# A change to a kernel

A Trainium2 kernel in raw Bass. Each change is traced through the code before it is run; then its result is given, and at the end why.

## The inputs

From the reference program:

~~~python
kernel_name = 'mk_xattn_ffn_d1_seqx_r8_828e6c'
~~~

The reference program's inputs, by name, type and shape:

~~~text
x: float32 [64, 128, 128]
ctx_768: float32 [64, 77, 96]
L0_xattn_q_w: float32 [128, 128]
L0_xattn_q_b: float32 [128]
L0_xattn_kv_w: float32 [96, 256]
L0_xattn_kv_b: float32 [256]
L0_xattn_proj_w: float32 [128, 128]
L0_xattn_proj_b: float32 [128]
L0_ffn_gamma: float32 [128]
L0_ffn_beta: float32 [128]
L0_ffn_router_w: float32 [8, 128]
L0_ffn_W1: float32 [8, 128, 512]
L0_ffn_W2: float32 [8, 512, 128]
~~~

## The kernel

This version passes the check below. Parts that the changes do not touch are left out, as marked.

~~~python
from contextlib import ExitStack
import concourse.bass as bass
from concourse import mybir
F = mybir.dt.float32
R = mybir.dt.float32r
U32 = mybir.dt.uint32
ALU = mybir.AluOpType
ACT = mybir.ActivationFunctionType
AX = mybir.AxisListType
NB, S, D = 64, 128, 128
CS, CD = 77, 96
H, HD = 16, 8
E, FF = 8, 512
NC = NB // 4
TC = 4 * S
KC = 4 * CS
SCALE = float(HD) ** -0.5
EPS = 1e-5
TEMP = 1.5
class Queue:
    def __init__(self, sems):
        self.items, self.sems, self.seen = [], sems, {}
    def wait(self, name, value):
        if value > self.seen.get(name, 0):
            self.seen[name] = value
            self.items.append((name, value))
    def do(self, fn, sem=None, n=1):
        self.items.append((fn, sem, n))
        if sem is not None:
            self.sems.count[sem] = self.sems.count.get(sem, 0) + n
    def emit(self, eng):
        for it in self.items:
            if isinstance(it[0], str):
                eng.wait_ge(self.sems[it[0]], it[1])
            else:
                ins = it[0](eng)
                if it[1] is not None:
                    ins.then_inc(self.sems[it[1]], it[2])
class Sems:
    def __init__(self, nc, ctx):
        self.nc, self.ctx, self.count, self.made = nc, ctx, {}, {}
    def __getitem__(self, name):
        if name not in self.made:
            self.made[name] = self.ctx.enter_context(self.nc.semaphore("s_" + name))
        return self.made[name]
class Banks:
    def __init__(self, name, tiles):
        self.name, self.tiles, self.n = name, tiles, 0
    def take(self, q):
        k = self.n
        self.n += 1
        slot, use = k % len(self.tiles), k // len(self.tiles)
        q.wait(f"{self.name}{slot}", use)
        return self.tiles[slot], f"{self.name}{slot}"
class InOrder(Banks):
    def take(self, q):
        k = self.n
        self.n += 1
        q.wait(self.name, k - len(self.tiles) + 1)
        return self.tiles[k % len(self.tiles)], self.name
def xattn_moe(nc, x, ctx_in, qw, qb, kw, kb, vw, vb, pw, pb, gam, bet, rwT, W1, W2, ident, sel, one24, iota, out):
    st = ExitStack()
    with st:
        sems = Sems(nc, st)
        pe, act, dve, pool, sp = (Queue(sems) for _ in range(5))
        def sbt(ctx, name, shape, dt=F):
            return ctx.enter_context(nc.sbuf_tensor(name, shape, dt))
        xres = nc.dram_tensor("xres", (NC, 128, 512), F, kind="Internal").ap()
        wsc = nc.dram_tensor("wsc", (NC, 32, 128), F, kind="Internal").ap()
        xnT = sbt(st, "xnT", [128, NC * TC])
        idf = sbt(st, "idf", [128, 128])
        sa = ExitStack()
        nm_ = [0]
        def A(shape, dt=F, n=1):
            nm_[0] += 1
            ts = [sbt(sa, f"a{nm_[0]}_{i}", shape, dt) for i in range(n)]
            return ts[0] if n == 1 else ts
        selr = A([128, 16, 128], R)
        qwh, qwl, rwh, rwl = (A([128, 128], R) for _ in range(4))
        kwh, kwl = (A([CD, 128], R) for _ in range(2))
        vwf = A([CD, 128])
        pwf = A([128, 128])
        vbb = A([CS, 128])
        pbb = A([128, 128])
        cols = A([128, 8])
        iot = A([128, 4, 8])
        nhalf = A([128, 4])
        xin = A([128, 4, 128], F, 4)
        cin = A([CS, 4, CD], F, 3)
        xh = A([128, 4, 128], F, 2)
        xTh = A([128, TC], R)
        xTl = A([128, TC], R)
        cf = A([CD, KC], F, 2)
        ch, cl = A([CD, KC], R), A([CD, KC], R)
        qf = A([128, TC])
        qh, ql = A([128, TC], R), A([128, TC], R)
        kf = A([128, KC])
        kh, kl = A([128, KC], R), A([128, KC], R)
        qc = A([128, 4, 4, S], R, 2)
        kc = A([128, 4, 4, CS], R, 2)
# ... lines 101 to 103 left out
        P = A([CS, 4 * S], F, 4)
# ... lines 105 to 107 left out
        rd = A([128, 16], F, 2)
        on = A([128, 128], F, 2)
        oT = A([128, 128], F, 2)
        x1 = A([128, 4, 128], F, 3)
        hh = A([128, 4, 128], F, 2)
        zz = A([128, 4, 128], F, 2)
        xr = A([128, 4, 128], F, 2)
        stg, wst = zz, hh[0]
        bst = A([128, 3, 4, 6])
        mv = A([128, 3, 4, 2], F, 2)
        rs = A([128, 3, 4], F, 2)
        ve = A([128, 3, 4], F, 2)
        ng = A([128, 3, 4], F, 2)
        zh, zl = A([128, TC], R), A([128, TC], R)
        lg = A([8, TC])
        sm = A([128, 4, 4, 8], F, 2)
        s4 = A([128, 3, 4], F, 2)
        m8 = A([128, 4, 8], F, 2)
        i8 = A([128, 4, 8], U32, 2)
        if8 = A([128, 4, 8], F, 2)
        wd = A([128, 4, 8], F, 2)
        wts = A([32, 128], F, 2)
        pa = ExitStack()
        def pt(ctx, name, n):
            return [ctx.enter_context(nc.psum_tensor(f"{name}{i}", [128, 512], F)) for i in range(n)]
        misc, bS, bT = Banks("misc", pt(pa, "pm", 3)), Banks("bS", pt(pa, "ps", 2)), Banks("bT", pt(pa, "pt", 2))
        bO = Banks("bO", pt(pa, "po", 1))
        def load(dst, src, sem):
            sp.do(lambda e: e.dma_start(dst, src), sem, 16)
        load(idf[:, :], ident, "ld_id")
        for t, (dst, src) in enumerate(((wst[:, 0, :], qw), (wst[0:CD, 1, :], kw), (wst[:, 2, 0:8], rwT), (vwf[:, :], vw),
                                        (pwf[:, :], pw), (vbb[:, :], vb), (pbb[:, :], pb), (cols[:, 0:1], qb),
                                        (cols[:, 1:2], kb), (cols[:, 2:3], gam), (cols[:, 3:4], bet),
                                        (cols[:, 4:5], one24), (iot[:, :, :], iota))):
            load(dst, src, "ld_w")
        n_ldw = sems.count["ld_w"]
        dve.do(lambda e: e.memset(bO.tiles[0][:, :], 0.0), "c_o")
        dve.do(lambda e: e.memset(nhalf[:, :], -0.5), "c_nh")
        for i in range(2):
# ... lines 147 to 153 left out
        dve.do(lambda e: e.memset(rwl[:, :].bitcast(F), 0.0), "c_rw")
        dve.wait("ld_w", n_ldw)
        dve.wait("c_rw", 2)
        dve.do(lambda e: e.tensor_scalar(cols[:, 0:1], cols[:, 0:1], SCALE, None, ALU.mult), "c_qb")
        for hi, src, k in ((qwh[:, :], wst[:, 0, :], "qw"), (kwh[:, :], wst[0:CD, 1, :], "kw"), (rwh[:, 0:8], wst[:, 2, 0:8], "rw")):
            dve.do(lambda e, hi=hi, src=src: e.tensor_copy(hi, src), "c_hi")
        dve.wait("c_hi", 3)
        for hi, lo, src in ((qwh[:, :], qwl[:, :], wst[:, 0, :]), (kwh[:, :], kwl[:, :], wst[0:CD, 1, :]),
                            (rwh[:, 0:8], rwl[:, 0:8], wst[:, 2, 0:8])):
            dve.do(lambda e, hi=hi, lo=lo, src=src: e.tensor_tensor(lo, src, hi.bitcast(F), ALU.subtract), "c_lo")
        for g in range(4):
            if g >= 2:
                sp.wait("c_sel", g - 1)
            load(stg[g % 2][:, :, :], sel[:, 4 * g:4 * g + 4, :], f"ld_sel{g % 2}")
            act.wait(f"ld_sel{g % 2}", 16 * (g // 2 + 1))
            act.do(lambda e, g=g: e.copy(selr[:, 4 * g:4 * g + 4, :], stg[g % 2][:, :, :]), "c_sel")
        done = {}
        def LX(c):
            if c >= 4:
                sp.wait(*done[("x1", 4 * (c - 4) + 3)])
            load(xin[c % 4][:, :, :], x[4 * c:4 * c + 4].rearrange("b n d -> n b d"), f"lx{c % 4}")
            if c >= 3:
                sp.wait("cT", c - 2)
            load(cin[c % 3][:, :, :], ctx_in[4 * c:4 * c + 4].rearrange("b m d -> m b d"), f"lc{c % 3}")
        def norm_stats(c, k, src):
            b = c % 2
            def stats(*i4):
                if c >= 1:
                    dve.wait(f"mv{k}", 4 * c)
                for i in i4:
                    dve.do(lambda e, i=i: e.bn_stats(bst[:, k, i, :], src[:, i, :]), f"bst{k}")
            def aggr():
                dve.wait(f"bst{k}", 4 * c + 4)
                if c >= 2:
                    dve.wait(f"rs{k}", c - 1)
                    dve.wait(f"nm_{k}", c - 1)
                for i in range(4):
                    dve.do(lambda e, i=i: e.bn_aggr(mv[b][:, k, i, :], bst[:, k, i, :]), f"mv{k}")
                pool.wait("c_nh", 1)
                pool.wait(f"mv{k}", 4 * c + 4)
                pool.do(lambda e: e.tensor_scalar(ve[b][:, k, :], mv[b][:, k, :, 1], EPS, None, ALU.add), f"ve{k}")
                pool.do(lambda e: e.tensor_scalar(ng[b][:, k, :], mv[b][:, k, :, 0], -1.0, None, ALU.mult), f"nm_{k}")
                pool.wait(f"ve{k}", c + 1)
                pool.do(lambda e: e.tensor_tensor(rs[b][:, k, :], ve[b][:, k, :], nhalf[:, :], ALU.pow), f"rs{k}")
            return [lambda: stats(0, 1), lambda: stats(2, 3), aggr]
        def norm_apply(c, k, dst, src, sem):
            b = c % 2
            pool.wait(f"rs{k}", c + 1)
            for i in range(4):
                pool.do(lambda e, i=i: e.tensor_scalar(dst[:, i, :], src[:, i, :], ng[b][:, k, i:i + 1], rs[b][:, k, i:i + 1],
                                                       ALU.add, ALU.mult), sem)
        def XH(c):
            if c >= 2:
                pool.wait("xT", c - 1)
            pool.wait(f"lx{c % 4}", 16 * (c // 4 + 1))
            norm_apply(c, 0, xh[c % 2], xin[c % 4], "xh")
        def XP(c):
            pool.wait("ld_w", n_ldw)
            pool.wait("xh", 4 * c + 4)
            for i in range(4):
                pool.do(lambda e, i=i: e.tensor_tensor(xin[c % 4][:, i, :], xin[c % 4][:, i, :], pbb[:, :], ALU.add), "xp")
        def LN1(c):
            steps = norm_stats(c, 0, xin[c % 4])
            return [lambda: dve.wait(f"lx{c % 4}", 16 * (c // 4 + 1)) or steps[0]()] + steps[1:]
        def XH(c):
            if c >= 2:
                dve.wait("xT", c - 1)
            norm_apply(c, 0, xh[c % 2], xin[c % 4], "xh")
        def XP(c):
            pool.wait("ld_w", n_ldw)
            pool.wait("xh", 4 * c + 4)
            for i in range(4):
                pool.do(lambda e, i=i: e.tensor_tensor(xin[c % 4][:, i, :], xin[c % 4][:, i, :], pbb[:, :], ALU.add), "xp")
        def XT(c):
            pe.wait("ld_id", 16)
            pe.wait("xh", 4 * c + 4)
            t, s = misc.take(pe)
            for i in range(4):
                pe.do(lambda e, i=i: e.transpose(t[:, i * 128:(i + 1) * 128], xh[c % 2][:, i, :], idf[:, :]),
                      "xT" if i == 3 else None)
            act.wait("xT", c + 1)
            act.wait("q", c)
            act.do(lambda e: e.copy(xTh[:, :], t[:, :]), "xTh")
            dve.wait("xTh", c + 1)
            dve.do(lambda e: e.tensor_tensor(xTl[:, :], t[:, :], xTh[:, :].bitcast(F), ALU.subtract), s)
            done[("xTl", c)] = (s, sems.count[s])
        def three(pe, out, w, xs, sem):
            (wh, wl), (xh_, xl) = w, xs
            pe.do(lambda e: e.matmul(out, wl, xh_, start=True, stop=False))
            pe.do(lambda e: e.matmul(out, wh, xh_, start=False, stop=False))
            pe.do(lambda e: e.matmul(out, wh, xl, start=False, stop=True), sem)
        def QP(c):
            pe.wait("c_lo", 3)
            pe.wait(*done[("xTl", c)])
            t, s = misc.take(pe)
            three(pe, t[:, :], (qwh[:, :], qwl[:, :]), (xTh[:, :], xTl[:, :]), "q")
# ... lines 250 to 253 left out
            done[("qf", c)] = (s, sems.count[s])
        def QH(c):
            dve.wait(*done[("qf", c)])
            dve.wait("qc", 4 * c)
            dve.do(lambda e: e.tensor_copy(qh[:, :], qf[:, :]), "qh")
        def QL(c):
            dve.wait("qh", c + 1)
            dve.do(lambda e: e.tensor_tensor(ql[:, :], qf[:, :], qh[:, :].bitcast(F), ALU.subtract), "ql")
        def CT(c):
            pe.wait(f"lc{c % 3}", 16 * (c // 3 + 1))
            t, s = misc.take(pe)
            for i in range(4):
                pe.do(lambda e, i=i: e.transpose(t[0:CD, i * CS:(i + 1) * CS], cin[c % 3][:, i, :], idf[0:CS, 0:CS]),
                      "cT" if i == 3 else None)
            act.wait("cT", c + 1)
            if c >= 2:
                act.wait("v", c - 1)
            act.do(lambda e: e.copy(cf[c % 2][:, :], t[0:CD, 0:KC]), s)
            done[("cf", c)] = (s, sems.count[s])
# ... lines 273 to 276 left out
        def CL(c):
            dve.wait("ch", c + 1)
            dve.do(lambda e: e.tensor_tensor(cl[:, :], cf[c % 2][:, :], ch[:, :].bitcast(F), ALU.subtract), "cl")
# ... lines 280 to 287 left out
        def KH(c):
            dve.wait(*done[("kf", c)])
            dve.wait("kc", 4 * c)
            dve.do(lambda e: e.tensor_copy(kh[:, :], kf[:, :]), "kh")
        def KL(c):
            dve.wait("kh", c + 1)
            dve.do(lambda e: e.tensor_tensor(kl[:, :], kf[:, :], kh[:, :].bitcast(F), ALU.subtract), "kl")
        def QC(c, g):
# ... lines 296 to 300 left out
            q = act if g % 2 else dve
            q.wait("qc", 4 * c + g + 1)
            if c >= 2:
                q.wait("S", 16 * (c - 1))
# ... lines 305 to 311 left out
            done[("qc", c, g)] = (s, sems.count[s])
        def KCOMB(c, g):
# ... lines 314 to 317 left out
            pe.do(lambda e: e.matmul(t[:, 0:KC], selr[:, 12 + g, :], kl[:, :], start=False, stop=True), "kc")
            act.wait("kc", 4 * c + g + 1)
            if c >= 2:
                act.wait("T", 16 * (c - 1))
# ... lines 322 to 324 left out
                                          bias=cols[:, 4:5]), s)
            done[("kc", c, g)] = (s, sems.count[s])
        def VP(c):
            pe.wait("ld_w", n_ldw)
            t, s = misc.take(pe)
            for i in range(4):
                pe.do(lambda e, i=i: e.matmul(t[0:CS, i * 128:(i + 1) * 128], cf[c % 2][:, i * CS:(i + 1) * CS], vwf[:, :],
                                              start=True, stop=True), "v" if i == 3 else None)
            dve.wait("v", c + 1)
            dve.wait("c_v9", 2)
            if c >= 2:
                dve.wait("Og", 16 * (c - 1))
            for i in range(4):
                dve.do(lambda e, i=i: e.tensor_tensor(v9[c % 2][:, i * H:(i + 1) * H, 0:8],
                                                      t[0:CS, i * 128:(i + 1) * 128].rearrange("p (h d) -> p h d", h=H),
                                                      vbb[:, :].rearrange("p (h d) -> p h d", h=H), ALU.add),
                       s if i == 3 else "v9")
            done[("v", c)] = (s, sems.count[s])
        def KD(p):
            c, i, s = p // 2, 2 * (p % 2), p % 2
            for g in range(4):
                sp.wait(*done[("kc", c, g)])
            sp.wait("c_kd", 2)
            if p >= 2:
                sp.wait("S", 8 * (p - 1))
            for j in range(4):
                load(kd[s][32 * j:32 * j + 32, :, :, j, :].rearrange("p i g m -> p (i g) m").bitcast(F),
                     kc[c % 2][32 * j:32 * j + 32, i:i + 2, :, :].rearrange("p i g m -> p (i g) m").bitcast(F), f"kd{s}")
        def QD(p):
            c, i, s = p // 2, 2 * (p % 2), p % 2
            for g in range(4):
                sp.wait(*done[("qc", c, g)])
            sp.wait("c_qd", 2)
            if p >= 2:
                sp.wait("T", 8 * (p - 1))
            for j in range(4):
                load(qd[s][32 * j:32 * j + 32, :, :, j, :].rearrange("p i g m -> p (i g) m").bitcast(F),
                     qc[c % 2][32 * j:32 * j + 32, i:i + 2, :, :].rearrange("p i g m -> p (i g) m").bitcast(F), f"qd{s}")
        def SC(b, g):
            c, i, p = b // 4, b % 4, b // 2
            pe.wait(*done[("qc", c, g)])
            pe.wait(f"kd{p % 2}", 64 * (p // 2 + 1))
            t, f = bS.take(pe)
# ... lines 368 to 432 left out
            done[("on", b)] = (f, sems.count[f])
# ... lines 434 to 452 left out
            done[("x1", b)] = (f, sems.count[f])
        def N2(c):
            steps = norm_stats(c, 1, x1[c % 3])
            def first():
                for b in range(4 * c, 4 * c + 4):
                    dve.wait(*done[("x1", b)])
                steps[0]()
            def apply():
                pool.wait("c_lo", 3)
                if c >= 2:
                    pool.wait("xr", 4 * (c - 1))
                    pool.wait("bst2", 4 * (c - 1))
                norm_apply(c, 1, hh[c % 2], x1[c % 3], "hh")
            return [first] + steps[1:] + [None] * 5 + [apply]
        def XR(c):
            pool.wait("hh", 4 * c + 4)
            if c >= 2:
                pool.wait(f"sx{c % 2}", 16 * (c // 2))
            for i in range(4):
                pool.do(lambda e, i=i: e.tensor_tensor(xr[c % 2][:, i, :], x1[c % 3][:, i, :], hh[c % 2][:, i, :], ALU.add), "xr")
            sp.wait("xr", 4 * c + 4)
            load(xres[c], xr[c % 2][:, :, :].rearrange("p a b -> p (a b)"), f"sx{c % 2}")
        def N3(c):
            steps = norm_stats(c, 2, hh[c % 2])
            def apply():
                pool.wait("c_sel", 4)
                if c >= 2:
                    pool.wait("zT", c - 1)
                norm_apply(c, 2, zz[c % 2], hh[c % 2], "zz")
            return [lambda: dve.wait("hh", 4 * c + 4) or steps[0]()] + steps[1:] + [None] * 5 + [apply]
        def ZT(c):
            pe.wait("zz", 4 * c + 4)
            t, f = misc.take(pe)
            for i in range(4):
                pe.do(lambda e, i=i: e.transpose(t[:, i * 128:(i + 1) * 128], zz[c % 2][:, i, :], idf[:, :]),
                      "zT" if i == 3 else None)
            act.wait("zT", c + 1)
            act.do(lambda e: e.activation(xnT[:, c * TC:(c + 1) * TC], t[:, :], ACT.Identity, bias=cols[:, 3:4],
                                          scale=cols[:, 2:3]), f)
            done[("xn", c)] = (f, sems.count[f])
        def ZH(c):
            dve.wait(*done[("xn", c)])
            dve.wait("rt", c)
            dve.do(lambda e: e.tensor_copy(zh[:, :], xnT[:, c * TC:(c + 1) * TC]), "zh")
        def ZL(c):
            dve.wait("zh", c + 1)
            dve.do(lambda e: e.tensor_tensor(zl[:, :], xnT[:, c * TC:(c + 1) * TC], zh[:, :].bitcast(F), ALU.subtract), "zl")
        def RT(c):
            pe.wait("zl", c + 1)
            t, f = misc.take(pe)
            three(pe, t[:, :], (rwh[:, :], rwl[:, :]), (zh[:, :], zl[:, :]), "rt")
# ... lines 504 to 506 left out
            done[("lg", c)] = (f, sems.count[f])
        def LT(c):
            b = c % 2
            pe.wait(*done[("lg", c)])
            t, f = misc.take(pe)
            for i in range(4):
                pe.do(lambda e, i=i: e.transpose(t[:, i * 8:(i + 1) * 8], lg[:, i * 128:(i + 1) * 128], idf[0:8, 0:8]),
                      "lT" if i == 3 else None)
            v = t[:, 0:32].rearrange("p (i e) -> p i e", e=8)
            dve.wait("lT", c + 1)
            dve.do(lambda e: e.tensor_reduce(s4[b][:, 0, :], v, AX.X, ALU.max), "r1")
            done[("lgt", c)] = (v, f)
        def LS(c):
            b = c % 2
            v, f = done[("lgt", c)]
            dve.wait("r1", c + 1)
            dve.do(lambda e: e.tensor_tensor(sm[b][:, 0, :, :], v, s4[b][:, 0, :].unsqueeze(2).to_broadcast([128, 4, 8]),
                                             ALU.subtract), f)
            act.wait(f, sems.count[f])
            act.do(lambda e: e.activation(sm[b][:, 1, :, :], sm[b][:, 0, :, :], ACT.Exp, scale=1.0 / TEMP), "r2")
        def TOP(c):
            b = c % 2
            s_, r_ = sm[b], s4[b]
            def total():
                dve.wait("r2", c + 1)
                dve.do(lambda e: e.tensor_reduce(r_[:, 1, :], s_[:, 1, :, :], AX.X, ALU.add), "r3")
            def inverse():
                dve.wait("r3", c + 1)
                dve.do(lambda e: e.reciprocal(r_[:, 2, :], r_[:, 1, :]), "r4")
            def probs():
                dve.wait("r4", c + 1)
                dve.do(lambda e: e.tensor_tensor(s_[:, 2, :, :], s_[:, 1, :, :],
                                                 r_[:, 2, :].unsqueeze(2).to_broadcast([128, 4, 8]), ALU.mult), "r5")
            def sort(*i4):
                dve.wait("r5", c + 1)
                for i in i4:
                    dve.do(lambda e, i=i: e.max(m8[b][:, i, :], s_[:, 2, i, :]), "r6")
            def index(*i4):
                dve.wait("r6", 4 * c + 4)
                for i in i4:
                    dve.do(lambda e, i=i: e.max_index(i8[b][:, i, :], m8[b][:, i, :], s_[:, 2, i, :]), "r7")
            def floats():
                dve.wait("r7", 4 * c + 4)
                dve.do(lambda e: e.tensor_copy(if8[b][:, :, :], i8[b][:, :, :]), "r8")
            def equal():
                dve.wait("r8", c + 1)
                for k in range(2):
                    dve.do(lambda e, k=k: e.tensor_tensor(s_[:, 3 * k, :, :], iot[:, :, :],
                                                          if8[b][:, :, k].unsqueeze(2).to_broadcast([128, 4, 8]),
                                                          ALU.is_equal), "r9")
            def either():
                dve.wait("r9", 2 * c + 2)
                dve.do(lambda e: e.tensor_tensor(s_[:, 0, :, :], s_[:, 0, :, :], s_[:, 3, :, :], ALU.add), "r10")
            def weights():
                dve.wait("r10", c + 1)
                if c >= 2:
                    dve.wait("wT", c - 1)
                dve.do(lambda e: e.tensor_tensor(wd[b][:, :, :], s_[:, 0, :, :], s_[:, 2, :, :], ALU.mult), "wd")
            return [total, inverse, probs, lambda: sort(0, 1), lambda: sort(2, 3), lambda: index(0, 1), lambda: index(2, 3), floats, equal, either, weights]
        def WT(c):
            b = c % 2
            pe.wait("wd", c + 1)
            t, f = misc.take(pe)
            pe.do(lambda e: e.transpose(t[0:32, 0:128], wd[b][:, :, :].rearrange("p a b -> p (a b)"), idf[:, :]), "wT")
            act.wait("wT", c + 1)
            if c >= 2:
                act.wait(f"sw{b}", 16 * (c // 2))
            act.do(lambda e: e.copy(wts[b][:, :], t[0:32, 0:128]), f)
            sp.wait(f, sems.count[f])
            load(wsc[c], wts[b][:, :], f"sw{b}")
        def at(c, *fns):
            return [lambda fn=fn: fn(c) for fn in fns] if 0 <= c < NC else []
        def front(c0, i):
            c, n = c0 + 1, c0 + 2
            if i == 0:
                return at(c, CT, XH, CH, CL, XT, XP)
            if i == 1:
                return at(c, KP, QP, KH) + at(n, LX) + at(c, KL, QH, QL) + [None]
            two = lambda *gs: [(lambda g=g: KCOMB(c, g)) if k == "k" else (lambda g=g: QC(c, g)) for k, g in gs] if 0 <= c < NC else []
            if i == 2:
                return two(("k", 0), ("k", 1), ("k", 2), ("k", 3), ("q", 0), ("q", 1))
            return two(("q", 2), ("q", 3)) + at(c, VP) + (LN1(n) if 0 <= n < NC else [])
        def after(c):
            gap = lambda n: [None] * n
            return (N2(c) + gap(7) + N3(c) + at(c, XR) + gap(8) + at(c, ZT) + gap(3) + at(c, ZH, ZL) + gap(3) + at(c, RT)
                    + gap(4) + [lambda: LT(c) or LS(c)] + gap(3) + TOP(c) + gap(2) + at(c, WT))
        tail = []
        ok = lambda b: 0 <= b < NB
        for t in range(-8, NB + 15):
            c0, i = divmod(t, 4)
            if i == 1 and 0 <= c0 - 2 < NC:
                tail += after(c0 - 2)
            near = front(c0, i)
            steps = []
            if t % 2 == 1 and ok(t + 1):
                KD((t + 1) // 2)
# ... lines 603 to 636 left out
            for f_ in near[fed:]:
                if f_:
                    f_()
        for f_ in tail:
            if f_:
                f_()
        endA = {k: v for k, v in sems.count.items() if v}
        sa.close()
        pa.close()
        sb_, pb_ = ExitStack(), ExitStack()
        nb = [0]
        def Bt(shape, dt=F, n=1):
            nb[0] += 1
            ts = [sbt(sb_, f"b{nb[0]}_{i}", shape, dt) for i in range(n)]
            return ts[0] if n == 1 else ts
        w1h, w1l, w2h, w2l = (Bt([128, E, 512], R) for _ in range(4))
        wraw = Bt([128, 2, 512], F, 2)
        gh, gl = Bt([128, TC], R, 2), Bt([128, TC], R, 2)
        sf, sh, sl = Bt([128, TC], F, 3), Bt([128, TC], R, 6), Bt([128, TC], R, 6)
        wb = Bt([128, TC], F, 4)
        ty = Bt([128, TC], F, 2)
        acc = Bt([128, TC], F, 2)
        xo = Bt([128, TC], F, 2)
        oo = Bt([128, TC], F, 2)
        bH, bY, bF = Banks("bH", pt(pb_, "qh", 4)), InOrder("yw", pt(pb_, "qy", 2)), InOrder("oo", pt(pb_, "qf", 1))
        for q in (pe, act, dve, sp):
            for k, v in endA.items():
                q.wait(k, v)
        W2v = W2.rearrange("e (k p) d -> e p k d", p=128)
        def WL(e_):
            s = e_ % 2
            if e_ >= 2:
                sp.wait("wlo", 2 * (e_ - 1))
            load(wraw[s][:, 0, :], W1[e_], f"wr{s}")
            load(wraw[s][:, 1, :].rearrange("p (k d) -> p k d", k=4), W2v[e_], f"wr{s}")
        def WS(e_):
            s = e_ % 2
            dve.wait(f"wr{s}", 32 * (e_ // 2 + 1))
            for hi, k in ((w1h, 0), (w2h, 1)):
                dve.do(lambda e, hi=hi, k=k: e.tensor_copy(hi[:, e_, :], wraw[s][:, k, :]), "whi")
            dve.wait("whi", 2 * e_ + 2)
            for hi, lo, k in ((w1h, w1l, 0), (w2h, w2l, 1)):
                dve.do(lambda e, hi=hi, lo=lo, k=k: e.tensor_tensor(lo[:, e_, :], wraw[s][:, k, :], hi[:, e_, :].bitcast(F),
                                                                  ALU.subtract), "wlo")
        def GP(c):
            s = c % 2
            if c >= 2:
                dve.wait("M1", 32 * (c - 1))
            dve.do(lambda e: e.tensor_copy(gh[s][:, :], xnT[:, c * TC:(c + 1) * TC]), "gh")
            dve.wait("gh", c + 1)
            dve.do(lambda e: e.tensor_tensor(gl[s][:, :], xnT[:, c * TC:(c + 1) * TC], gh[s][:, :].bitcast(F), ALU.subtract), "gl")
        def WB(u):
            c, e_, s = u // E, u % E, u % 4
            if u >= 4:
                sp.wait("yw", u - 3)
            src = wsc[c].rearrange("(t e) n -> e t n", t=4)[e_].partition_broadcast(128)
            load(wb[s][:, :].rearrange("p (t n) -> p t n", t=4), src, f"wb{s}")
        def M1(u, f):
            c, e_, k = u // E, u % E, 4 * u + f
            pe.wait("wlo", 2 * min(u + 1, E))
            pe.wait("gl", c + 1)
            t, s = bH.take(pe)
            fs = slice(f * 128, (f + 1) * 128)
            three(pe, t[:, :], (w1h[:, e_, fs], w1l[:, e_, fs]), (gh[c % 2][:, :], gl[c % 2][:, :]), "M1")
            act.wait("M1", k + 1)
            if k >= 3:
                act.wait("sl", k - 2)
            act.do(lambda e: e.activation(sf[k % 3][:, :], t[:, :], ACT.Silu), "sf")
            if k >= 6:
                act.wait("M2", k - 5)
            act.do(lambda e: e.activation(sh[k % 6][:, :], t[:, :], ACT.Silu), s)
            dve.wait("sf", k + 1)
            dve.wait(s, sems.count[s])
            if k >= 6:
                dve.wait("M2", k - 5)
            dve.do(lambda e: e.tensor_tensor(sl[k % 6][:, :], sf[k % 3][:, :], sh[k % 6][:, :].bitcast(F), ALU.subtract), "sl")
        def M2(u, f):
            c, e_, k = u // E, u % E, 4 * u + f
            pe.wait("sl", k + 1)
            if f == 0:
                M2.t, _ = bY.take(pe)
            t = M2.t
            fs = slice(f * 128, (f + 1) * 128)
            pe.do(lambda e: e.matmul(t[:, :], w2l[:, e_, fs], sh[k % 6][:, :], start=(f == 0), stop=False))
            pe.do(lambda e: e.matmul(t[:, :], w2h[:, e_, fs], sh[k % 6][:, :], start=False, stop=False))
            pe.do(lambda e: e.matmul(t[:, :], w2h[:, e_, fs], sl[k % 6][:, :], start=False, stop=(f == 3)), "M2")
        def YW(u):
            c, e_, s = u // E, u % E, u % 4
            t = M2.t
            dve.wait("M2", 4 * u + 4)
            dve.wait(f"wb{s}", 16 * (u // 4 + 1))
            if e_ == 0:
                if c >= 2:
                    dve.wait("fT", c - 1)
                dve.do(lambda e: e.tensor_tensor(acc[c % 2][:, :], t[:, :], wb[s][:, :], ALU.mult), "yw")
            else:
                dve.do(lambda e: e.tensor_tensor(ty[u % 2][:, :], t[:, :], wb[s][:, :], ALU.mult), "yw")
            dve.wait("yw", u + 1)
            if e_:
                if e_ > 1:
                    dve.wait("ac", c * 7 + e_ - 1)
                dve.do(lambda e: e.tensor_tensor(acc[c % 2][:, :], acc[c % 2][:, :], ty[u % 2][:, :], ALU.add), "ac")
        def XO(c):
            s = c % 2
            if c >= 2:
                sp.wait("oo", c - 1)
            load(xo[s][:, :], xres[c], f"xo{s}")
        def FIN(c):
            s = c % 2
            pe.wait("ac", 7 * c + 7)
            t, f = bF.take(pe)
            for i in range(4):
                pe.do(lambda e, i=i: e.transpose(t[:, i * 128:(i + 1) * 128], acc[s][:, i * 128:(i + 1) * 128], idf[:, :]),
                      "fT" if i == 3 else None)
            dve.wait("fT", c + 1)
            dve.wait(f"xo{s}", 16 * (c // 2 + 1))
            if c >= 2:
                dve.wait(f"so{s}", 16 * (c // 2))
            dve.do(lambda e: e.tensor_tensor(oo[s][:, :], t[:, :], xo[s][:, :], ALU.add), "oo")
            sp.wait("oo", c + 1)
            load(out[4 * c:4 * c + 4].rearrange("b n d -> n b d"), oo[s][:, :].rearrange("p (b d) -> p b d", b=4), f"so{s}")
        WL(0)
        WL(1)
        WB(0)
        WB(1)
        GP(0)
        NU = NC * E
        LAG = 3
        for k in range(4 * NU + LAG + 1):
            u, f = divmod(k, 4)
            c, e_ = divmod(u, E)
            if u < NU:
                if f == 0:
                    if u < E:
                        WS(u)
                        if u + 2 < E:
                            WL(u + 2)
                    if u + 2 < NU:
                        WB(u + 2)
                    if e_ == 4:
                        XO(c)
                        if c + 1 < NC:
                            GP(c + 1)
                M1(u, f)
            k2 = k - LAG
            if 0 <= k2 < 4 * NU:
                u2, f2 = divmod(k2, 4)
                M2(u2, f2)
                if f2 == 3:
                    YW(u2)
            if k >= 4 * E and (k - 4 * E) % (4 * E) == 6:
                FIN((k - 4 * E) // (4 * E))
        FIN(NC - 1)
        for s in range(2):
            sp.wait(f"so{s}", 16 * (NC // 2))
            sp.wait(f"sx{s}", 16 * (NC // 2))
            sp.wait(f"sw{s}", 16 * (NC // 2))
        block = st.enter_context(nc.Block())
        @block.sync
        def _(e):
            sp.emit(e)
        @block.tensor
        def _(e):
            pe.emit(e)
        @block.scalar
        def _(e):
            act.emit(e)
        @block.vector
        def _(e):
            dve.emit(e)
        @block.gpsimd
        def _(e):
            pool.emit(e)
        pb_.close()
        sb_.close()
def _selectors():
    import numpy as np
    sel = np.zeros((128, 16, 128), np.float32)
    for kind, parts in enumerate(((0, 2), (1,), (0, 1), (2,))):
        for g in range(4):
            for j in range(4):
                for d in range(HD):
                    for p in parts:
                        sel[(4 * g + j) * HD + d, 4 * kind + g, 32 * j + 8 * p + d] = 1.0
    return sel
def kernel(**inputs):
# ... lines 823 to 828 left out
    one24 = np.zeros((128, 1), np.float32)
    one24[24] = 1.0
    iota = np.broadcast_to(np.arange(8, dtype=np.float32), (128, 4, 8))
# ... lines 832 to 842 left out
    for name, a in args:
        a = np.ascontiguousarray(a)
        arrays[f"in_{name}"] = a
        aps.append(nc.dram_tensor(f"in_{name}", a.shape, mybir.dt.from_np(a.dtype), kind="ExternalInput").ap())
    o = nc.dram_tensor("out_0", (NB, S, D), F, kind="ExternalOutput").ap()
# ... lines 848 to 851 left out
~~~

## The check

Each version is built for the chip and then run in the instruction-level simulator with its race detector on. The run must end, and the outputs must be finite and agree with the reference within bounds. A version can fail by a data race, a semaphore race, a deadlock, NaN or inf, wrong values, a read of memory that it has not written, or a refusal by the build. The simulator fills memory that was never written with NaN and refuses most reads of bytes that still belong to an earlier tile.

## Change 1, to the kernel above

~~~diff
--- before.py
+++ after.py
@@ -46,11 +46,14 @@
 class Banks:
     def __init__(self, name, tiles):
         self.name, self.tiles, self.n = name, tiles, 0
+        self.turn, self.uses = list(range(len(tiles))), [0] * len(tiles)
+    def free(self, q, slot):
+        q.wait(f"{self.name}{slot}", self.uses[slot])
     def take(self, q):
-        k = self.n
+        slot = self.turn[self.n % len(self.turn)]
         self.n += 1
-        slot, use = k % len(self.tiles), k // len(self.tiles)
-        q.wait(f"{self.name}{slot}", use)
+        self.free(q, slot)
+        self.uses[slot] += 1
         return self.tiles[slot], f"{self.name}{slot}"
 class InOrder(Banks):
     def take(self, q):
@@ -75,21 +78,45 @@
             nm_[0] += 1
             ts = [sbt(sa, f"a{nm_[0]}_{i}", shape, dt) for i in range(n)]
             return ts[0] if n == 1 else ts
-        selr = A([128, 16, 128], R)
-        qwh, qwl, rwh, rwl = (A([128, 128], R) for _ in range(4))
+        def K(shape, dt=F, n=1):
+            nm_[0] += 1
+            ts = [sbt(st, f"k{nm_[0]}_{i}", shape, dt) for i in range(n)]
+            return ts[0] if n == 1 else ts
+        selr = K([128, 16, 128], R)
+        rwh, rwl = (K([128, 128], R) for _ in range(2))
+        cols = K([128, 8])
+        iot = K([128, 4, 8])
+        nhalf = K([128, 4])
+        xh = K([128, 4, 128], F, 2)
+        xTh = K([128, TC], R)
+        xTl = K([128, TC], R)
+        x1 = K([128, 4, 128], F, 3)
+        hh = K([128, 4, 128], F, 2)
+        zz = K([128, 4, 128], F, 2)
+        xr = K([128, 4, 128], F, 2)
+        bst = K([128, 3, 4, 6])
+        mv = K([128, 3, 4, 2], F, 2)
+        rs = K([128, 3, 4], F, 2)
+        ve = K([128, 3, 4], F, 2)
+        ng = K([128, 3, 4], F, 2)
+        zh, zl = K([128, TC], R), K([128, TC], R)
+        lg = K([8, TC])
+        sm = K([128, 4, 4, 8], F, 2)
+        s4 = K([128, 3, 4], F, 2)
+        m8 = K([128, 4, 8], F, 2)
+        i8 = K([128, 4, 8], U32, 2)
+        if8 = K([128, 4, 8], F, 2)
+        wd = K([128, 4, 8], F, 2)
+        wts = K([32, 128], F, 2)
+        stg, wst = zz, hh[0]
+        qwh, qwl = (A([128, 128], R) for _ in range(2))
         kwh, kwl = (A([CD, 128], R) for _ in range(2))
         vwf = A([CD, 128])
         pwf = A([128, 128])
         vbb = A([CS, 128])
         pbb = A([128, 128])
-        cols = A([128, 8])
-        iot = A([128, 4, 8])
-        nhalf = A([128, 4])
         xin = A([128, 4, 128], F, 4)
         cin = A([CS, 4, CD], F, 3)
-        xh = A([128, 4, 128], F, 2)
-        xTh = A([128, TC], R)
-        xTl = A([128, TC], R)
         cf = A([CD, KC], F, 2)
         ch, cl = A([CD, KC], R), A([CD, KC], R)
         qf = A([128, TC])
@@ -108,39 +135,28 @@
         rd = A([128, 16], F, 2)
         on = A([128, 128], F, 2)
         oT = A([128, 128], F, 2)
-        x1 = A([128, 4, 128], F, 3)
-        hh = A([128, 4, 128], F, 2)
-        zz = A([128, 4, 128], F, 2)
-        xr = A([128, 4, 128], F, 2)
-        stg, wst = zz, hh[0]
-        bst = A([128, 3, 4, 6])
-        mv = A([128, 3, 4, 2], F, 2)
-        rs = A([128, 3, 4], F, 2)
-        ve = A([128, 3, 4], F, 2)
-        ng = A([128, 3, 4], F, 2)
-        zh, zl = A([128, TC], R), A([128, TC], R)
-        lg = A([8, TC])
-        sm = A([128, 4, 4, 8], F, 2)
-        s4 = A([128, 3, 4], F, 2)
-        m8 = A([128, 4, 8], F, 2)
-        i8 = A([128, 4, 8], U32, 2)
-        if8 = A([128, 4, 8], F, 2)
-        wd = A([128, 4, 8], F, 2)
-        wts = A([32, 128], F, 2)
-        pa = ExitStack()
         def pt(ctx, name, n):
             return [ctx.enter_context(nc.psum_tensor(f"{name}{i}", [128, 512], F)) for i in range(n)]
-        misc, bS, bT = Banks("misc", pt(pa, "pm", 3)), Banks("bS", pt(pa, "ps", 2)), Banks("bT", pt(pa, "pt", 2))
-        bO = Banks("bO", pt(pa, "po", 1))
+        misc, bS, bT = Banks("misc", pt(st, "pm", 3)), Banks("bS", pt(st, "ps", 2)), Banks("bT", pt(st, "pt", 2))
+        bO = Banks("bO", pt(st, "po", 1))
         def load(dst, src, sem):
             sp.do(lambda e: e.dma_start(dst, src), sem, 16)
+        def x_load(c):
+            load(xin[c % 4][:, :, :], x[4 * c:4 * c + 4].rearrange("b n d -> n b d"), f"lx{c % 4}")
+        def c_load(c):
+            load(cin[c % 3][:, :, :], ctx_in[4 * c:4 * c + 4].rearrange("b m d -> m b d"), f"lc{c % 3}")
+        x_load(0)
         load(idf[:, :], ident, "ld_id")
-        for t, (dst, src) in enumerate(((wst[:, 0, :], qw), (wst[0:CD, 1, :], kw), (wst[:, 2, 0:8], rwT), (vwf[:, :], vw),
-                                        (pwf[:, :], pw), (vbb[:, :], vb), (pbb[:, :], pb), (cols[:, 0:1], qb),
-                                        (cols[:, 1:2], kb), (cols[:, 2:3], gam), (cols[:, 3:4], bet),
-                                        (cols[:, 4:5], one24), (iot[:, :, :], iota))):
+        c_load(0)
+        for dst, src in ((wst[:, 0, :], qw), (wst[0:CD, 1, :], kw), (wst[:, 2, 0:8], rwT), (cols[:, 0:1], qb),
+                         (cols[:, 1:2], kb), (cols[:, 4:5], one24)):
             load(dst, src, "ld_w")
-        n_ldw = sems.count["ld_w"]
+        for g in range(2):
+            load(stg[g][:, :, :], sel[:, 4 * g:4 * g + 4, :], f"ld_sel{g}")
+        for dst, src in ((vwf[:, :], vw), (pwf[:, :], pw), (vbb[:, :], vb), (pbb[:, :], pb), (cols[:, 2:3], gam),
+                         (cols[:, 3:4], bet), (iot[:, :, :], iota)):
+            load(dst, src, "ld_v")
+        n_ldw, n_ldv = sems.count["ld_w"], sems.count["ld_v"]
         dve.do(lambda e: e.memset(bO.tiles[0][:, :], 0.0), "c_o")
         dve.do(lambda e: e.memset(nhalf[:, :], -0.5), "c_nh")
         for i in range(2):
@@ -164,17 +180,19 @@
         for g in range(4):
             if g >= 2:
                 sp.wait("c_sel", g - 1)
-            load(stg[g % 2][:, :, :], sel[:, 4 * g:4 * g + 4, :], f"ld_sel{g % 2}")
+                load(stg[g % 2][:, :, :], sel[:, 4 * g:4 * g + 4, :], f"ld_sel{g % 2}")
             act.wait(f"ld_sel{g % 2}", 16 * (g // 2 + 1))
             act.do(lambda e, g=g: e.copy(selr[:, 4 * g:4 * g + 4, :], stg[g % 2][:, :, :]), "c_sel")
         done = {}
         def LX(c):
             if c >= 4:
                 sp.wait(*done[("x1", 4 * (c - 4) + 3)])
-            load(xin[c % 4][:, :, :], x[4 * c:4 * c + 4].rearrange("b n d -> n b d"), f"lx{c % 4}")
+            if c >= 1:
+                x_load(c)
             if c >= 3:
                 sp.wait("cT", c - 2)
-            load(cin[c % 3][:, :, :], ctx_in[4 * c:4 * c + 4].rearrange("b m d -> m b d"), f"lc{c % 3}")
+            if c >= 1:
+                c_load(c)
         def norm_stats(c, k, src):
             b = c % 2
             def stats(*i4):
@@ -202,16 +220,6 @@
             for i in range(4):
                 pool.do(lambda e, i=i: e.tensor_scalar(dst[:, i, :], src[:, i, :], ng[b][:, k, i:i + 1], rs[b][:, k, i:i + 1],
                                                        ALU.add, ALU.mult), sem)
-        def XH(c):
-            if c >= 2:
-                pool.wait("xT", c - 1)
-            pool.wait(f"lx{c % 4}", 16 * (c // 4 + 1))
-            norm_apply(c, 0, xh[c % 2], xin[c % 4], "xh")
-        def XP(c):
-            pool.wait("ld_w", n_ldw)
-            pool.wait("xh", 4 * c + 4)
-            for i in range(4):
-                pool.do(lambda e, i=i: e.tensor_tensor(xin[c % 4][:, i, :], xin[c % 4][:, i, :], pbb[:, :], ALU.add), "xp")
         def LN1(c):
             steps = norm_stats(c, 0, xin[c % 4])
             return [lambda: dve.wait(f"lx{c % 4}", 16 * (c // 4 + 1)) or steps[0]()] + steps[1:]
@@ -220,7 +228,7 @@
                 dve.wait("xT", c - 1)
             norm_apply(c, 0, xh[c % 2], xin[c % 4], "xh")
         def XP(c):
-            pool.wait("ld_w", n_ldw)
+            pool.wait("ld_v", n_ldv)
             pool.wait("xh", 4 * c + 4)
             for i in range(4):
                 pool.do(lambda e, i=i: e.tensor_tensor(xin[c % 4][:, i, :], xin[c % 4][:, i, :], pbb[:, :], ALU.add), "xp")
@@ -325,12 +333,13 @@
                                           bias=cols[:, 4:5]), s)
             done[("kc", c, g)] = (s, sems.count[s])
         def VP(c):
-            pe.wait("ld_w", n_ldw)
+            pe.wait("ld_v", n_ldv)
             t, s = misc.take(pe)
             for i in range(4):
                 pe.do(lambda e, i=i: e.matmul(t[0:CS, i * 128:(i + 1) * 128], cf[c % 2][:, i * CS:(i + 1) * CS], vwf[:, :],
                                               start=True, stop=True), "v" if i == 3 else None)
             dve.wait("v", c + 1)
+            dve.wait("ld_v", n_ldv)
             dve.wait("c_v9", 2)
             if c >= 2:
                 dve.wait("Og", 16 * (c - 1))
@@ -487,6 +496,7 @@
                 pe.do(lambda e, i=i: e.transpose(t[:, i * 128:(i + 1) * 128], zz[c % 2][:, i, :], idf[:, :]),
                       "zT" if i == 3 else None)
             act.wait("zT", c + 1)
+            act.wait("ld_v", n_ldv)
             act.do(lambda e: e.activation(xnT[:, c * TC:(c + 1) * TC], t[:, :], ACT.Identity, bias=cols[:, 3:4],
                                           scale=cols[:, 2:3]), f)
             done[("xn", c)] = (f, sems.count[f])
@@ -590,12 +600,47 @@
             gap = lambda n: [None] * n
             return (N2(c) + gap(7) + N3(c) + at(c, XR) + gap(8) + at(c, ZT) + gap(3) + at(c, ZH, ZL) + gap(3) + at(c, RT)
                     + gap(4) + [lambda: LT(c) or LS(c)] + gap(3) + TOP(c) + gap(2) + at(c, WT))
+        wraw = [xh]
+        W2v = W2.rearrange("e (k p) d -> e p k d", p=128)
+        def WL(e_):
+            s = e_ % 2
+            if e_ >= 2:
+                sp.wait("wlo", 2 * (e_ - 1))
+            if e_ == 0:
+                sp.wait("xT", NC)
+            load(flat(wraw[s][0]), W1[e_], f"wr{s}")
+            load(flat(wraw[s][1]).rearrange("p (k d) -> p k d", k=4), W2v[e_], f"wr{s}")
+        def flat(t):
+            return t[:, :, :].rearrange("p a b -> p (a b)") if len(t.shape) == 3 else t[:, :]
+        def WS(e_, w):
+            s = e_ % 2
+            pool.wait(f"wr{s}", 32 * (e_ // 2 + 1))
+            for k in range(2):
+                pool.do(lambda e, k=k: e.tensor_copy(w(2 * k, e_), flat(wraw[s][k])), "whi")
+            pool.wait("whi", 2 * e_ + 2)
+            for k in range(2):
+                pool.do(lambda e, k=k: e.tensor_tensor(w(2 * k + 1, e_), flat(wraw[s][k]), w(2 * k, e_).bitcast(F),
+                                                       ALU.subtract), "wlo")
+        def GP(c, hi, lo):
+            dve.wait(*done[("xn", c)])
+            dve.do(lambda e: e.tensor_copy(hi[:, :], xnT[:, c * TC:(c + 1) * TC]), "gh")
+            dve.wait("gh", c + 1)
+            dve.do(lambda e: e.tensor_tensor(lo[:, :], xnT[:, c * TC:(c + 1) * TC], hi[:, :].bitcast(F), ALU.subtract), "gl")
+        def first_load():
+            WL(0)
+            pool.wait("qc", 4 * NC)
+            pool.wait("kc", 4 * NC)
+            WS(0, lambda kind, e_: selr[:, 4 * kind:4 * kind + 4, :].rearrange("p a b -> p (a b)"))
+            dve.wait("q", NC)
+            GP(0, xTh, xTl)
         tail = []
         ok = lambda b: 0 <= b < NB
-        for t in range(-8, NB + 15):
+        for t in range(-8, NB + 4):
             c0, i = divmod(t, 4)
             if i == 1 and 0 <= c0 - 2 < NC:
                 tail += after(c0 - 2)
+            if t == NB - 2:
+                first_load()
             near = front(c0, i)
             steps = []
             if t % 2 == 1 and ok(t + 1):
@@ -637,67 +682,54 @@
             for f_ in near[fed:]:
                 if f_:
                     f_()
-        for f_ in tail:
-            if f_:
-                f_()
+        tail += after(NC - 1)
+        misc.turn = [2]
         endA = {k: v for k, v in sems.count.items() if v}
         sa.close()
-        pa.close()
-        sb_, pb_ = ExitStack(), ExitStack()
+        sb_ = ExitStack()
         nb = [0]
         def Bt(shape, dt=F, n=1):
             nb[0] += 1
             ts = [sbt(sb_, f"b{nb[0]}_{i}", shape, dt) for i in range(n)]
             return ts[0] if n == 1 else ts
-        w1h, w1l, w2h, w2l = (Bt([128, E, 512], R) for _ in range(4))
-        wraw = Bt([128, 2, 512], F, 2)
-        gh, gl = Bt([128, TC], R, 2), Bt([128, TC], R, 2)
+        wx = Bt([128, E - 1, 4, 512], R)
+        wraw.append([Bt([128, 512]), Bt([128, 512])])
+        gh, gl = [xTh, Bt([128, TC], R)], [xTl, Bt([128, TC], R)]
         sf, sh, sl = Bt([128, TC], F, 3), Bt([128, TC], R, 6), Bt([128, TC], R, 6)
         wb = Bt([128, TC], F, 4)
         ty = Bt([128, TC], F, 2)
         acc = Bt([128, TC], F, 2)
         xo = Bt([128, TC], F, 2)
         oo = Bt([128, TC], F, 2)
-        bH, bY, bF = Banks("bH", pt(pb_, "qh", 4)), InOrder("yw", pt(pb_, "qy", 2)), InOrder("oo", pt(pb_, "qf", 1))
-        for q in (pe, act, dve, sp):
+        bH = Banks("bH", bS.tiles + bT.tiles)
+        bY, bF = InOrder("yw", [misc.tiles[0], bO.tiles[0]]), InOrder("oo", [misc.tiles[1]])
+        for q in (act, dve, pool, sp):
             for k, v in endA.items():
                 q.wait(k, v)
-        W2v = W2.rearrange("e (k p) d -> e p k d", p=128)
-        def WL(e_):
-            s = e_ % 2
-            if e_ >= 2:
-                sp.wait("wlo", 2 * (e_ - 1))
-            load(wraw[s][:, 0, :], W1[e_], f"wr{s}")
-            load(wraw[s][:, 1, :].rearrange("p (k d) -> p k d", k=4), W2v[e_], f"wr{s}")
-        def WS(e_):
-            s = e_ % 2
-            dve.wait(f"wr{s}", 32 * (e_ // 2 + 1))
-            for hi, k in ((w1h, 0), (w2h, 1)):
-                dve.do(lambda e, hi=hi, k=k: e.tensor_copy(hi[:, e_, :], wraw[s][:, k, :]), "whi")
-            dve.wait("whi", 2 * e_ + 2)
-            for hi, lo, k in ((w1h, w1l, 0), (w2h, w2l, 1)):
-                dve.do(lambda e, hi=hi, lo=lo, k=k: e.tensor_tensor(lo[:, e_, :], wraw[s][:, k, :], hi[:, e_, :].bitcast(F),
-                                                                  ALU.subtract), "wlo")
-        def GP(c):
-            s = c % 2
-            if c >= 2:
-                dve.wait("M1", 32 * (c - 1))
-            dve.do(lambda e: e.tensor_copy(gh[s][:, :], xnT[:, c * TC:(c + 1) * TC]), "gh")
-            dve.wait("gh", c + 1)
-            dve.do(lambda e: e.tensor_tensor(gl[s][:, :], xnT[:, c * TC:(c + 1) * TC], gh[s][:, :].bitcast(F), ALU.subtract), "gl")
+        for b_ in (bS, bT):
+            for s_ in range(2):
+                b_.free(pe, s_)
+        def W(kind, e_):
+            if e_ == 0:
+                return selr[:, 4 * kind:4 * kind + 4, :].rearrange("p a b -> p (a b)")
+            return wx[:, e_ - 1, kind, :]
         def WB(u):
-            c, e_, s = u // E, u % E, u % 4
+            (c, e_), s = units[u], u % 4
             if u >= 4:
                 sp.wait("yw", u - 3)
+            sp.wait(f"sw{c % 2}", 16 * (c // 2 + 1))
             src = wsc[c].rearrange("(t e) n -> e t n", t=4)[e_].partition_broadcast(128)
             load(wb[s][:, :].rearrange("p (t n) -> p t n", t=4), src, f"wb{s}")
+        units = [(c, e_) for e_ in range(E) for c in range(2)] + [(c, e_) for c in range(2, NC) for e_ in range(E)]
+        last = {c: units.index((c, E - 1)) for c in range(NC)}
+        accs = {}
         def M1(u, f):
-            c, e_, k = u // E, u % E, 4 * u + f
-            pe.wait("wlo", 2 * min(u + 1, E))
+            (c, e_), k = units[u], 4 * u + f
+            pe.wait("wlo", 2 * e_ + 2)
             pe.wait("gl", c + 1)
             t, s = bH.take(pe)
             fs = slice(f * 128, (f + 1) * 128)
-            three(pe, t[:, :], (w1h[:, e_, fs], w1l[:, e_, fs]), (gh[c % 2][:, :], gl[c % 2][:, :]), "M1")
+            three(pe, t[:, :], (W(0, e_)[:, fs], W(1, e_)[:, fs]), (gh[c % 2][:, :], gl[c % 2][:, :]), "M1")
             act.wait("M1", k + 1)
             if k >= 3:
                 act.wait("sl", k - 2)
@@ -711,17 +743,21 @@
                 dve.wait("M2", k - 5)
             dve.do(lambda e: e.tensor_tensor(sl[k % 6][:, :], sf[k % 3][:, :], sh[k % 6][:, :].bitcast(F), ALU.subtract), "sl")
         def M2(u, f):
-            c, e_, k = u // E, u % E, 4 * u + f
+            (c, e_), k = units[u], 4 * u + f
             pe.wait("sl", k + 1)
+            if k == 0:
+                misc.free(pe, 0)
+                misc.free(pe, 1)
+                bO.free(pe, 0)
             if f == 0:
                 M2.t, _ = bY.take(pe)
             t = M2.t
             fs = slice(f * 128, (f + 1) * 128)
-            pe.do(lambda e: e.matmul(t[:, :], w2l[:, e_, fs], sh[k % 6][:, :], start=(f == 0), stop=False))
-            pe.do(lambda e: e.matmul(t[:, :], w2h[:, e_, fs], sh[k % 6][:, :], start=False, stop=False))
-            pe.do(lambda e: e.matmul(t[:, :], w2h[:, e_, fs], sl[k % 6][:, :], start=False, stop=(f == 3)), "M2")
+            pe.do(lambda e: e.matmul(t[:, :], W(3, e_)[:, fs], sh[k % 6][:, :], start=(f == 0), stop=False))
+            pe.do(lambda e: e.matmul(t[:, :], W(2, e_)[:, fs], sh[k % 6][:, :], start=False, stop=False))
+            pe.do(lambda e: e.matmul(t[:, :], W(2, e_)[:, fs], sl[k % 6][:, :], start=False, stop=(f == 3)), "M2")
         def YW(u):
-            c, e_, s = u // E, u % E, u % 4
+            (c, e_), s = units[u], u % 4
             t = M2.t
             dve.wait("M2", 4 * u + 4)
             dve.wait(f"wb{s}", 16 * (u // 4 + 1))
@@ -734,16 +770,18 @@
             dve.wait("yw", u + 1)
             if e_:
                 if e_ > 1:
-                    dve.wait("ac", c * 7 + e_ - 1)
+                    dve.wait("ac", accs[c])
                 dve.do(lambda e: e.tensor_tensor(acc[c % 2][:, :], acc[c % 2][:, :], ty[u % 2][:, :], ALU.add), "ac")
+                accs[c] = sems.count["ac"]
         def XO(c):
             s = c % 2
             if c >= 2:
                 sp.wait("oo", c - 1)
+            sp.wait(f"sx{s}", 16 * (c // 2 + 1))
             load(xo[s][:, :], xres[c], f"xo{s}")
         def FIN(c):
             s = c % 2
-            pe.wait("ac", 7 * c + 7)
+            pe.wait("ac", accs[c])
             t, f = bF.take(pe)
             for i in range(4):
                 pe.do(lambda e, i=i: e.transpose(t[:, i * 128:(i + 1) * 128], acc[s][:, i * 128:(i + 1) * 128], idf[:, :]),
@@ -755,37 +793,43 @@
             dve.do(lambda e: e.tensor_tensor(oo[s][:, :], t[:, :], xo[s][:, :], ALU.add), "oo")
             sp.wait("oo", c + 1)
             load(out[4 * c:4 * c + 4].rearrange("b n d -> n b d"), oo[s][:, :].rearrange("p (b d) -> p b d", b=4), f"so{s}")
-        WL(0)
         WL(1)
         WB(0)
         WB(1)
-        GP(0)
+        GP(1, gh[1], gl[1])
+        WS(1, W)
         NU = NC * E
         LAG = 3
         for k in range(4 * NU + LAG + 1):
             u, f = divmod(k, 4)
-            c, e_ = divmod(u, E)
             if u < NU:
+                c, e_ = units[u]
                 if f == 0:
-                    if u < E:
-                        WS(u)
-                        if u + 2 < E:
-                            WL(u + 2)
+                    if u % 2 == 0 and u < 2 * E - 4:
+                        WL(u // 2 + 2)
+                        WS(u // 2 + 2, W)
                     if u + 2 < NU:
                         WB(u + 2)
                     if e_ == 4:
                         XO(c)
-                        if c + 1 < NC:
-                            GP(c + 1)
                 M1(u, f)
+                n = c + 1
+                if c >= 1 and n < NC and ((n > 2 and f == 3 and e_ == 3) or (n == 2 and f == 0 and e_ == E - 1)):
+                    dve.wait("M1", 4 * last[n - 2] + 4)
+                    GP(n, gh[n % 2], gl[n % 2])
             k2 = k - LAG
             if 0 <= k2 < 4 * NU:
                 u2, f2 = divmod(k2, 4)
                 M2(u2, f2)
                 if f2 == 3:
                     YW(u2)
-            if k >= 4 * E and (k - 4 * E) % (4 * E) == 6:
-                FIN((k - 4 * E) // (4 * E))
+            for c in range(NC):
+                if k == 4 * last[c] + 10:
+                    FIN(c)
+            for _ in range(2):
+                f_ = tail.pop(0) if tail else None
+                if f_:
+                    f_()
         FIN(NC - 1)
         for s in range(2):
             sp.wait(f"so{s}", 16 * (NC // 2))
@@ -807,7 +851,6 @@
         @block.gpsimd
         def _(e):
             pool.emit(e)
-        pb_.close()
         sb_.close()
 def _selectors():
     import numpy as np
~~~

### Trace

1. Hunks in order.
- `Banks`: adds `turn`, `uses`, `free`; `take` waits on the per-slot use count.
- Allocation: `selr`, `xh`, `xTh/xTl` and the tail's tiles move to `st` through `K`; all 8 PSUM banks move to `st`.
- Loads: `x_load(0)`, `c_load(0)` and two `sel` loads come early; `ld_w` splits into `ld_w` (6 loads) and `ld_v` (7).
- `LX` skips c=0; the shadowed first `XH`/`XP` go.
- `XP`, `VP`, `ZT` wait on `ld_v`.
- `WL`, `WS` (now on pool), `GP`, `first_load` reuse `xh`, `selr`, `xTh/xTl`; the loop ends at t=67.
- The tail is deferred; `misc.turn = [2]`; `wx`; `bH/bY/bF` alias phase A banks; pe leaves the `endA` barrier, pool joins.
- `units` order; new waits in `WB`, `XO`, `M2`; `accs`; new `GP`, `FIN`, tail schedule.

2. `take`: with `turn=[0,1,2]`, slot is n%3 and `uses[slot]` is n//3, as before. After `turn=[2]` each take waits for all earlier releases of slot 2; the tail order ZT, RT, LT/LS, WT releases before each next take.

3. SBUF. New persistent: `xnT` 32768, `idf` 512, `selr` 8192, `rwh/rwl` 1024, `xh` 4096, `xTh/xTl` 4096, `x1` 6144, `hh`,`zz`,`xr` 12288, `zh/zl` 4096, `lg` 2048, `sm` 1024, `wts` 1024, `m8,i8,if8,wd` 1024, small ones about 1100: about 79400 bytes. Phase B: `wx` 7·4·2048=57344, `wraw[1]` 4096, `gh/gl` 4096, `sf/sh/sl` 30720, `wb` 8192, `ty,acc,xo,oo` 16384: 120832. Total about 200300 bytes against about 208 KiB (212992). It fits by 12 KiB. Phase A holds the same tiles as before.

4. Readers of `ld_v` data. `vwf`, `vbb`, `pbb`, `cols[:, 2:4]` get explicit waits. `iot` is read on dve in `equal`, after dve's `ld_v` wait in `VP(0)`. `pwf` is read in left-out lines; pe's `VP(0)` wait at t=-1 precedes batch 0's projection. KCOMB, ONT and kernel are partly left out. `act` reads `cols[:, 4:5]` after waits chained through `c_lo`, which follows dve's `ld_w` wait.

5. `first_load` at t=62. `front(14, ·)` emitted XT(15), QP(15), QC/KCOMB(15) at t=56..59, so `xT`=16, `q`=16, `qc`=`kc`=64 are already emitted and final. `sp.wait("xT", 16)` covers both `xh` readers; `qc`/`kc` 64 cover the `selr` readers; `q` 16 covers `xTh/xTl` and, through `done[("xTl", 15)]`, dve's read of `xTh`. `done[("xn", 0)]` exists long before.

6. Pool legality in `WS`. Operands are SBUF only, so the PSUM ban is kept. New is a float32r output from GpSimd `tensor_copy` and `tensor_tensor`. The Trainium skill does not say whether that engine writes float32r; the point stays open as a risk. `pool.wait("whi", 2*e_+2)` orders the read of hi after its write.

7. Semaphores `wr{s}`. `WL(0)` brings `wr0` to 32, waited by `WS(0)`. `WL(2)` waits `wlo` 2 first, so 32 is consumed before new increments; `WS(2)` waits 64. `WL(3)` waits `wlo` 4 (`WS(1)`), last `WL(7)` at u=10 waits 12. `M1` waits `2*e_+2`; maximum 16 is reached by `WS(7)`.

8. Is `endA` satisfiable? It counts only emitted increments. Every emitted wait names a count from work earlier in emission, unless a left-out line differs; the deferred tail is a suffix of the same list. Whether all 64 batches finish by t=67 depends on left-out lines; if not, `N2(15)` would miss `done[("x1", 63)]`. The old range to t=78 existed to add `after(15)` at t=69, now appended directly.

9. pe without the barrier. `M1(0, ·)` reads `selr`, `xTh/xTl` behind `wlo` 2, `gl` 1 and writes `bS/bT` behind `b_.free(pe, s_)`. `M2` at k=0 frees misc 0, misc 1, `bO`; it also waits `sl` 1, which dve raises after its `endA` waits. A misc slot 0/1 taken by an LT before the cut is released in the same lambda by LS, so no release is stranded. pe's reads of `wx`, `sh`, `gh[1]` follow writers that passed `endA`.

10. Waits on `sw`, `sx`. `WB(0)` waits `sw0` 16, `WB(1)` `sw1` 16; can several increments meet them? sp has already waited `endA` for larger values, and `Queue.wait` drops values not above `seen`. For late chunks: `after` has 8+7+8+1+8+1+3+2+3+1+4+1+3+11+2+1=64 entries; at two per k the tail drains within about 32 steps per pending chunk, far before `WB` for c=14 (k near 440). Earlier, each `load(wsc[c])` follows act's wait on the previous full `sw` count, and `WB` for c=14 waits 128, the final value. If WT(13) is deferred, `sw1` 112 is waited by act in WT(15) and later by sp; sp issues both DMAs, and act's wait precedes the second. The values are unambiguous.

11. `GP` schedule. `last[0]`=14, `last[1]`=15, `last[c]`=8c+7. n=2 is emitted at u=15, f=0, k=60, waiting `M1` 60: all c=0 units (last index 59) have read `gh[0]`. n=3 at u=19, f=3 waits 64; n=15 at u=115 waits 4·111+4=448, already emitted. At u=7 (c=1, e_=3) n=2 fails `n > 2`. `gl` counts run 1..16 in chunk order. `GP(2)` at k=60 precedes `M1(16,0)` at k=64.

12. `acc` and `ty` with interleaving. c=0 uses `acc[0]`, `ty[0]` (even u). YW(u+2) rewrites `ty[0]` after YW(u)'s add read it; between them YW(u+1) waits `ac` only on its own chunk. For u=2 then 4: add(2) is `ac` 1, add(3) has `e_`=1 and no wait, so the write in YW(4) has no `ac` wait before it. Both are on dve, whose queue is strict FIFO per the Trainium skill's PSUM page, and YW(3) waits `yw` 4 for a mul issued after add(2); the hazard is write after read, with later dve work completed between. In YW(5), `accs[1]`=2 is waited after the write to `ty[1]`; the earlier `ac` 1 wait and `yw` 5 wait lie between. This closes if completion on dve follows queue order.

13. `FIN`. FIN(0) at k=66: YW(14) at k=62, `accs[0]` final. FIN(1) at 70, YW(15) at 66, emitted before FIN(0) but `accs[0]` unchanged. YW(16) at k=70 waits `fT` 1 from FIN(0). FIN(15) would need k=518; the loop ends at 515, so it runs once after. `XO(0)`, `XO(1)` at u=8, 9; `XO(2)` at u=20 (k=80) waits `oo` 1, emitted at 66. `XO(3)` waits `oo` 2.

14. Weighing. No step shows a certain fault. Open are the float32r writes on GpSimd (step 6), the shortened loop (step 8) and the `ty` reuse (step 12). The riskiest new access is the overwrite of `selr` as expert 0 weights, closed by `pool.wait("qc", 4 * NC)` and `pool.wait("kc", 4 * NC)`. The forecast is a pass.

Verdict before the run: it passes the check (chance of passing: 57 in 100).

### Result

The version failed with a data race.

~~~text
RaceCondition: Single-core race (core 0)
READ(idf) without proper synchronization with prior op WRITE(idf) that updates s_ld_id to 16, but this READ only waited on s_ld_id >= 0. The prior op is SDMA packets on HWDGE queue of SP (qSPDynamicHW) engines 0,1,2,3,4,5,6,7,8,9,10,11,12,13,14,15 (#1 on engine 0).
Prior Instruction I-53 :  SP DMACopy out=[dt.float32@idf_set:[[128, 128], [1, 128]]] in=[dt.float32@in_ident_set:[[128, 128], [1, 128]]] queue=qSPDynamicHW mode=Copy oob_is_err=True cce_op=AluOpType.bypass single_packet=False ant_dge_precooked=True  update:S[s_ld_id]+=16
Current Instruction I-1179 :  PE Matmult wait:S[s_lc0]>=16 out=[dt.float32@pm0_set:[[512, 96], [1, 77]]] in=[dt.float32@idf_set:[[128, 77], [1, 77]], dt.float32@a38_0_set:[[384, 77], [1, 96]]] start_tensor_calc=True stop_tensor_calc=True is_transpose=True tile_size=(128, 128) tile_position=(0, 0) 
~~~

## Trying a fix

The message names a PE transpose that writes pm0, reads idf[0:77, 0:77] and a38_0, and waits only on s_lc0 >= 16. That is CT(0) into misc slot 0. The load of idf raises s_ld_id to 16, but this read waited on it at 0. PE first waits for ld_id in XT, and front(c0, 0) lists CT before XT. Formerly cin was loaded in LX(0), after sp had waited on c_sel, behind sel loads issued after idf; that chain likely covered idf. The hoisted c_load(0) removes it. Its 77 rows give k = 11, so its semaphore orders nothing for the idf data on the remaining engines. PE must wait for ld_id at 16 before the first transpose. CT is the place, since later idf readers on PE inherit it and the early loads stay. Other printed readers of early loads have their own or chained waits.

~~~diff
--- before.py
+++ after.py
@@ -269,4 +269,5 @@
             dve.do(lambda e: e.tensor_tensor(ql[:, :], qf[:, :], qh[:, :].bitcast(F), ALU.subtract), "ql")
         def CT(c):
+            pe.wait("ld_id", 16)
             pe.wait(f"lc{c % 3}", 16 * (c // 3 + 1))
             t, s = misc.take(pe)
~~~

CT(0) now waits for all 16 increments of ld_id, which only the idf load raises, so the read follows the whole write. That load waits on nothing, so no deadlock can come of it, and no space or count changes. The remaining risk is a fault this one hid: a left-out reader of pwf or cols that relied on the old load order, the bO slot count in left-out lines, or the ty reuse. Printed waits appear to cover these, so a pass is likelier. Chance of passing: 77 in 100.

The patched version passed the check.

The run confirms that the wait added to `CT` removes the reported race and that no further fault stops the check; the patched version was not run on a chip. The patch cures the fault. It gives up only the chance for `CT(0)` to start before `idf` has landed, and every hoisted load stays. `Queue.wait` now drops the same wait in `XT`.

## Why change 1 failed

The Trainium skill, "DMA: Bandwidth & Descriptors", states that a semaphore increment lands after every earlier write of its own SDMA engine. A 128-partition `sel` load uses all 16 engines, so the old waits on it covered `idf`. The `cin` load uses engines 0 to 10. By the page's swizzle, partition 76 of `idf` comes from engine 8·1 + (19 & 7) = 11, so a chip could read that row stale (not run).

The trace in hindsight. Step 1 noted "`x_load(0)`, `c_load(0)` and two `sel` loads come early", and no later step took up the hoisted loads. Step 4 checked "Readers of `ld_v` data" and, of the other loads, only `cols[:, 4:5]`, so the readers of `idf` and the wait on `ld_id` were never visited. The trace assumed without checking that moving a load earlier only relaxes timing. The printed code showed the gap: `at(c, CT, XH, CH, CL, XT, XP)` puts `CT` before PE's only printed `ld_id` wait, and `CS` is 77.

Step 10 miscounts: `N2` and `N3` each return 1+2+5+1 = 9 entries, so `after` has 66, not 64; its conclusion is unaffected. The open points of steps 6, 8 and 12 stand unchanged in the patched version, which passed. That settles step 8, since a missing `done[("x1", 63)]` would have stopped the build; steps 6 and 12 it settles for the build and the simulator only.

To carry over. When a DMA is hoisted above waits on its issuing queue, list every tensor that the instructions behind the wait on it read, constants such as an identity included, and find for each a wait, direct or through a chain of waits, that still covers its load. Without such a chain, a later DMA's semaphore covers an earlier DMA of the same HWDGE queue only on the engines that the later one uses.
